# A change to a kernel

A Trainium2 kernel in Tile for eight cores. Each change is traced through the code before it is run; then its result is given, and at the end why.

## The inputs

From the reference program:

~~~python
kernel_name = 'mk_cond_resid_d2_seqx_r2_4a87ed'
_drawn_inputs = setup_float32
def setup_float32(seed: int=0):
    np.random.seed(seed)
    _w = jnp.asarray
    def _rec_inputs():
        import jax
        import jax.numpy as jnp
        _rk = jax.random.key(0)
        x = -0.000125 + 0.9999 * jax.random.normal(jax.random.fold_in(_rk, 1), (4, 1024, 512), jnp.float32)
        _lenS = 1024 - jax.random.randint(jax.random.fold_in(_rk, 7), (4,), 0, max(1, 1024 // 4) + 1, jnp.int32)
        _lenS2 = 1024 - jax.random.randint(jax.random.fold_in(_rk, 8), (4,), 0, max(1, 1024 // 4) + 1, jnp.int32)
        cond_1024 = 0.00513981 + 1.0024 * jax.random.normal(jax.random.fold_in(_rk, 11), (4, 512), jnp.float32)
        return (x, cond_1024)
    x, cond_1024 = _rec_inputs()
    def _L0_cond_setup():
        import jax, jax.numpy as jnp
        import numpy as np
        IN_FEATURES = 512
        OUT_FEATURES = 512
        BATCH = 32
        SEQ = 512
        EPS = 1e-08
        key = jax.random.key(0)
        k1, k2, k3 = jax.random.split(key, 3)
        Efou = jax.random.normal(k1, (BATCH, SEQ, IN_FEATURES), dtype=jnp.float32)
        y = jax.random.normal(k2, (BATCH, IN_FEATURES), dtype=jnp.float32)
        weight = jax.random.normal(k3, (IN_FEATURES, OUT_FEATURES), dtype=jnp.float32)
        return {'Efou': Efou, 'y': y, 'weight': weight}
    _L0_cond_all = _L0_cond_setup()
    _L0_cond_in = {k: v for k, v in _L0_cond_all.items() if k in ('weight',)}
    del _L0_cond_all
    def _L1_cond_setup():
        import jax, jax.numpy as jnp
        import numpy as np
        D, HS, HE, E, K = (512, 1024, 512, 8, 2)
        B, T = (4, 512)
        N_SHARED = 1
        key = jax.random.key(0)
        ks = jax.random.split(key, 9)
        g = lambda k, shape, s: jax.random.normal(k, shape, jnp.float32) * s
        return {'x': g(ks[0], (B, T, D), 1.0), 't_emb': g(ks[1], (B, D), 1.0), 'router_W': g(ks[2], (2 * D, E), 0.01), 'router_bias': jnp.zeros((E,), jnp.float32), 'w1': g(ks[3], (D, HS), 0.02), 'w3': g(ks[4], (D, HS), 0.02), 'w2': g(ks[5], (HS, D), 0.02), 'W1e': g(ks[6], (E, D, HE), 0.02), 'W2e': g(ks[7], (E, HE, D), 0.02)}
    _L1_cond_all = _L1_cond_setup()
    _L1_cond_in = {k: v for k, v in _L1_cond_all.items() if k in ('router_W', 'router_bias', 'w1', 'w3', 'w2', 'W1e', 'W2e')}
    del _L1_cond_all
    return {'x': x, 'cond_1024': cond_1024, 'L0_cond_weight': _L0_cond_in['weight'], 'L1_cond_router_W': _L1_cond_in['router_W'], 'L1_cond_router_bias': _L1_cond_in['router_bias'], 'L1_cond_w1': _L1_cond_in['w1'], 'L1_cond_w3': _L1_cond_in['w3'], 'L1_cond_w2': _L1_cond_in['w2'], 'L1_cond_W1e': _L1_cond_in['W1e'], 'L1_cond_W2e': _L1_cond_in['W2e']}
def setup_float32(seed=0):
    import zlib
    import numpy as np
    out = dict(_drawn_inputs(seed))
    spreads = {'L1_cond_router_bias': (0.0, 0.769)}
    factors = {'L1_cond_router_W': 19.985}
    for name, (base, spread) in spreads.items():
        noise = np.random.default_rng([zlib.crc32(name.encode()), seed]).standard_normal(out[name].shape)
        drawn = base * np.exp(spread * noise) if base else spread * noise
        out[name] = jnp.asarray(drawn.astype(out[name].dtype))
    for name, factor in factors.items():
        out[name] = (out[name] * factor).astype(out[name].dtype)
    return out
def setup_inputs():
    return {k: jnp.asarray(v).astype(jnp.bfloat16) for k, v in setup_float32(0).items()}
~~~

## The kernel

This version passes the check below.

~~~python
from contextlib import ExitStack
from concourse import bass, mybir
from concourse.libnrt import PhysicalAddress, get_dma_mask_from_physical, logical_to_physical_core_id
BF = mybir.dt.bfloat16
F32 = mybir.dt.float32
U32 = mybir.dt.uint32
I32 = mybir.dt.int32
ALU = mybir.AluOpType
ACTF = mybir.ActivationFunctionType
AX = mybir.AxisListType
T = 512
NT = 4
K = 4
MAXT = 15
BASET = 10
def input_shard_spec():
    return {
        "x": (("core_a", "core_b"), "hbm", None),
        "cond_1024": (("core_a", "core_b"), None),
    }
def kernel(tc, ins, outs):
    nc = tc.nc
    V = nc.vector
    x, cond = ins["x"], ins["cond_1024"]
    out = outs[0]
    W0d, W1d, W2d = ins["L0_cond_weight"], ins["L1_cond_W1e"], ins["L1_cond_W2e"]
    xd = nc.dram_tensor("x2_rows", [T, 512], BF)
    yd = nc.dram_tensor("y_rows", [MAXT * 128, 512], BF)
    with ExitStack() as es:
        C = es.enter_context(tc.sbuf_pool(name="const", bufs=1))
        W = es.enter_context(tc.sbuf_pool(name="work", bufs=2))
        S4 = es.enter_context(tc.sbuf_pool(name="silu", bufs=4))
        R = es.enter_context(tc.sbuf_pool(name="routed", bufs=3))
        PS = es.enter_context(tc.psum_pool(name="ps", bufs=2))
        PT = es.enter_context(tc.psum_pool(name="pt", bufs=2))
        PH = es.enter_context(tc.psum_pool(name="ph", bufs=2))
        PY = es.enter_context(tc.psum_pool(name="py", bufs=2))
        early = ExitStack()
        E = early.enter_context(tc.sbuf_pool(name="early", bufs=1))
        xn = E.tile([128, NT, 512], BF, name="xn")
        w0 = E.tile([128, K, 512], BF, name="w0")
        c4 = C.tile([4, 128], BF, name="c4")
        def load_w0(eng, j):
            eng.dma_start(out=w0[:, 2 * j:2 * j + 2, :],
                          in_=W0d[256 * j:256 * j + 256, :].rearrange("(k p) c -> p k c", p=128))
        nc.scalar.dma_start(out=c4[:], in_=cond[0, :].rearrange("(k p) -> k p", p=128))
        for j in range(2):
            nc.sync.dma_start(out=xn[:, 2 * j:2 * j + 2, :],
                              in_=x[0, 256 * j:256 * j + 256, :].rearrange("(i p) c -> p i c", p=128))
        load_w0(nc.scalar, 0)
        load_w0(nc.sync, 1)
        rw = C.tile([128, 8, 8], BF, name="rw")
        nc.sync.dma_start(out=rw[:], in_=ins["L1_cond_router_W"].rearrange("(k p) e -> p k e", p=128))
        rb = C.tile([128, 8], BF, name="rb")
        nc.sync.dma_start(out=rb[:], in_=ins["L1_cond_router_bias"][:].unsqueeze(0).to_broadcast([128, 8]))
        w1 = C.tile([128, K, 1024], BF, name="w1")
        w3 = C.tile([128, K, 1024], BF, name="w3")
        for j in range(2):
            c = slice(512 * j, 512 * j + 512)
            nc.sync.dma_start(out=w1[:, :, c], in_=ins["L1_cond_w1"][:, c].rearrange("(k p) c -> p k c", p=128))
            nc.sync.dma_start(out=w3[:, :, c], in_=ins["L1_cond_w3"][:, c].rearrange("(k p) c -> p k c", p=128))
        w2 = C.tile([128, 8, 512], BF, name="w2")
        nc.sync.dma_start(out=w2[:], in_=ins["L1_cond_w2"].rearrange("(k p) c -> p k c", p=128))
        ET = mybir.EngineType
        order = ExitStack()
        order.enter_context(tc.manual_schedule(engines={ET.PE, ET.DVE, ET.Activation, ET.Pool, ET.SP}))
        wz = C.tile([128, 512], BF, name="wz")
        V.memset(wz[:], 0.0)
        ones1 = C.tile([128, 1], BF, name="ones1")
        V.memset(ones1[:], 1.0)
        onesM = C.tile([128, 128], BF, name="onesM")
        V.memset(onesM[:], 1.0)
        mhalf = C.tile([128, K], F32, name="mhalf")
        V.memset(mhalf[:], -0.5)
        ident = C.tile([128, 128], BF, name="ident")
        nc.gpsimd.affine_select(out=ident[:], in_=onesM[:], pattern=[[1, 128]], compare_op=ALU.is_equal,
                                fill=0.0, base=0, channel_multiplier=-1)
        wu = PY.tile([128, 512], F32, name="py")
        for _ in range(6):
            nc.tensor.matmul(wu[:, :], wz[:, 0:128], wz[:, :], start=True, stop=True)
        dummy = C.tile([128, 1], F32, name="dummy")
        nc.scalar.activation(dummy[:], wz[:, 0:1], ACTF.Sigmoid)
        cps = PY.tile([128, K], BF, name="py")
        nc.tensor.transpose(cps[:, :], c4[:, :], ident[:4, :4])
        cT = C.tile([128, K], F32, name="cT")
        V.tensor_copy(cT[:], cps[:, :])
        ys = C.tile([128, K], F32, name="ys")
        V.tensor_scalar(out=ys[:], in0=cT[:], scalar1=float(512.0 ** -0.5), scalar2=None, op0=ALU.mult)
        xT = C.tile([128, K, T], BF, name="xT")
        we = E.tile([128, K, 512], BF, name="we")
        sq = E.tile([128, K, 512], BF, name="sq")
        tps = []
        for k in range(K):
            tp = (PT, PT, PS, PS)[k].tile([128, T], BF, name=("pt", "pt", "ps", "ps")[k])
            for i in range(NT):
                nc.tensor.transpose(tp[:, i * 128:(i + 1) * 128], xn[:, i, k * 128:(k + 1) * 128], ident[:])
            tps.append(tp)
        def make_we(k):
            V.tensor_scalar(out=we[:, k, :], in0=w0[:, k, :], scalar1=ys[:, k:k + 1], scalar2=None, op0=ALU.mult)
        V.tensor_copy(xT[:, 0, :], tps[0][:, :])
        nc.scalar.copy(xT[:, 1, :], tps[1][:, :])
        make_we(0)
        V.tensor_copy(xT[:, 2, :], tps[2][:, :])
        nc.scalar.copy(xT[:, 3, :], tps[3][:, :])
        for k in range(1, K):
            make_we(k)
        for k in range(K):
            if k % 2:
                V.tensor_tensor(out=sq[:, k, :], in0=we[:, k, :], in1=we[:, k, :], op=ALU.mult)
            else:
                nc.scalar.activation(sq[:, k, :], w0[:, k, :], ACTF.Square, scale=ys[:, k:k + 1])
        cB = C.tile([128, K, 128], BF, name="cB")
        for k in range(K):
            nc.gpsimd.tensor_copy(cB[:, k, :], cT[:, k:k + 1].to_broadcast([128, 128]))
        ps4 = [P.tile([128, T], F32, name=n) for P, n in ((PT, "pt"), (PT, "pt"), (PH, "ph"), (PH, "ph"))]
        vps = PY.tile([128, K], F32, name="py")
        for k in range(K):
            for o in range(K):
                nc.tensor.matmul(ps4[o][:, :], we[:, k, o * 128:(o + 1) * 128], xT[:, k, :], start=k == 0, stop=k == K - 1)
            if k == 1:
                for o in range(K):
                    for j in range(K):
                        nc.tensor.matmul(vps[:, o:o + 1], sq[:, j, o * 128:(o + 1) * 128], ones1[:, :], start=j == 0, stop=j == K - 1)
        ve = C.tile([128, K], F32, name="ve")
        V.tensor_scalar(out=ve[:], in0=vps[:, :], scalar1=1e-8, scalar2=None, op0=ALU.add)
        d = C.tile([128, K], F32, name="d")
        nc.gpsimd.tensor_tensor(out=d[:], in0=ve[:], in1=mhalf[:], op=ALU.pow)
        def iota(name, shape, pattern, base=0, cm=0, dt=F32):
            t = C.tile(shape, dt, name=name)
            nc.gpsimd.iota(t[:], pattern=pattern, base=base, channel_multiplier=cm,
                           allow_small_or_imprecise_dtypes=True)
            return t
        iota8 = iota("iota8", [128, 8], [[1, 8]])
        iotaS = iota("iotaS", [128, 128], [[1, 128]], base=1, dt=BF)
        tneg = iota("tneg", [128, MAXT], [[-128, MAXT]], base=1)
        iotaT = iota("iotaT", [1, MAXT], [[1, MAXT]])
        thr = iota("thr", [128, 8, 4], [[0, 8], [128, 4]])
        MV = C.tile([128, NT, 2], BF, name="MV")
        nc.gpsimd.iota(MV[:, :, 0:1], pattern=[[0, NT], [0, 1]], base=0, channel_multiplier=1,
                       allow_small_or_imprecise_dtypes=True)
        nc.gpsimd.iota(MV[:, :, 1:2], pattern=[[128, NT], [0, 1]], base=0, channel_multiplier=0,
                       allow_small_or_imprecise_dtypes=True)
        tri = C.tile([128, 128], BF, name="tri")
        nc.gpsimd.affine_select(out=tri[:], in_=onesM[:], pattern=[[1, 128]], compare_op=ALU.is_gt,
                                fill=0.0, base=0, channel_multiplier=-1)
        ut = C.tile([128, 8, 8], F32, name="ut")
        nc.gpsimd.memset(ut[:], 1.0)
        nc.gpsimd.affine_select(out=ut[:], in_=ut[:], pattern=[[1, 8], [-1, 8]], compare_op=ALU.is_ge,
                                fill=0.0, base=0, channel_multiplier=0)
        x2T = C.tile([128, K, T], BF, name="x2T")
        g = C.tile([128, 8, T], BF, name="g")
        sh = {}
        def shared_mm(h, w, pool, name, ks=range(K)):
            if (h, w) not in sh:
                sh[h, w] = pool.tile([128, T], F32, name=name)
            wt = w1 if w == 0 else w3
            for k in ks:
                nc.tensor.matmul(sh[h, w][:, :], wt[:, k, h * 128:(h + 1) * 128], x2T[:, k, :], start=k == 0, stop=k == K - 1)
        def shared_silu(h):
            sl = S4.tile([128, T], BF, name="sl")
            h3 = S4.tile([128, T], BF, name="h3")
            nc.scalar.activation(sl[:], sh[h, 0][:, :], ACTF.Silu)
            nc.scalar.copy(h3[:], sh[h, 1][:, :])
            return lambda: nc.gpsimd.tensor_tensor(out=g[:, h, :], in0=h3[:], in1=sl[:], op=ALU.mult)
        def half(n):
            h, w = divmod(n, 2)
            shared_mm(h, w, PS, "ps")
            if w == 0:
                th = W.tile([128, T], F32, name="th")
                sl = W.tile([128, T], BF, name="slt")
                nc.scalar.activation(th[:], sh[h, 0][:, :], ACTF.Tanh, scale=0.5)
                V.scalar_tensor_tensor(out=sl[:], in0=th[:], scalar=1.0, in1=sh[h, 0][:, :], op0=ALU.add, op1=ALU.mult)
                sh[h, 2] = sl
            else:
                V.scalar_tensor_tensor(out=g[:, h, :], in0=sh[h, 1][:, :], scalar=0.5, in1=sh[h, 2][:], op0=ALU.mult, op1=ALU.mult)
        x2n = C.tile([128, NT, 512], BF, name="x2n")
        lp = PY.tile([128, NT, 8], F32, name="py")
        for i in range(NT):
            for k in range(K):
                nc.tensor.matmul(lp[:, i, :], cB[:, k, :], rw[:, 4 + k, :], start=i == 0 and k == 0, stop=False)
        tpn = {}
        def trans(i, ks=range(K)):
            if i not in tpn:
                tpn[i] = PT.tile([128, 512], BF, name="pt")
            for k in ks:
                nc.tensor.transpose(tpn[i][:, k * 128:(k + 1) * 128], x2T[:, k, i * 128:(i + 1) * 128], ident[:])
        for o in range(K):
            V.scalar_tensor_tensor(out=x2T[:, o, :], in0=ps4[o][:, :], scalar=d[:, o:o + 1], in1=xT[:, o, :],
                                   op0=ALU.mult, op1=ALU.add)
            for i in range(NT):
                nc.tensor.matmul(lp[:, i, :], x2T[:, o, i * 128:(i + 1) * 128], rw[:, o, :], start=False, stop=o == K - 1 and i == NT - 1)
            shared_mm(0, 0, PS, "ps", [o])
            shared_mm(0, 1, PS, "ps", [o])
        s = C.tile([128, NT, 8], F32, name="s")
        nc.scalar.activation(s[:], lp[:, :, :], ACTF.Sigmoid)
        nc.scalar.activation(dummy[:], wz[:, 0:1], ACTF.Silu)
        trans(0)
        nc.scalar.copy(x2n[:, 0, :], tpn[0][:, :])
        trans(1)
        nc.scalar.copy(x2n[:, 1, :], tpn[1][:, :])
        shared_mm(1, 0, PH, "ph")
        mul = {0: shared_silu(0)}
        sel = C.tile([128, NT, 8], F32, name="sel")
        V.tensor_tensor(out=sel[:], in0=s[:], in1=rb[:].unsqueeze(1).to_broadcast([128, NT, 8]), op=ALU.add)
        m8 = C.tile([128, NT, 8], F32, name="m8")
        ix = C.tile([128, NT, 8], U32, name="ix")
        for i in range(NT):
            V.max(m8[:, i, :], sel[:, i, :])
        for i in range(NT):
            V.max_index(ix[:, i, :], m8[:, i, :], sel[:, i, :])
        OH = C.tile([128, 2, NT, 8], F32, name="OH")
        V.tensor_tensor(out=OH[:], in0=iota8[:].unsqueeze(1).unsqueeze(1).to_broadcast([128, 2, NT, 8]),
                        in1=ix[:, :, 0:2].rearrange("p i k -> p k i").unsqueeze(3).to_broadcast([128, 2, NT, 8]), op=ALU.is_equal)
        M = C.tile([128, NT, 8], BF, name="M")
        V.tensor_tensor(out=M[:], in0=OH[:, 0], in1=OH[:, 1], op=ALU.add)
        ct = PY.tile([128, 8], F32, name="py")
        rk = PY.tile([128, NT, 8], F32, name="py")
        for i in range(NT):
            nc.tensor.matmul(ct[:, :], onesM[:], M[:, i, :], start=i == 0, stop=i == NT - 1)
        for i in range(NT):
            nc.tensor.matmul(rk[:, i, :], tri[:], M[:, i, :], start=True, stop=i == 0)
            for j in range(i):
                nc.tensor.matmul(rk[:, i, :], onesM[:], M[:, j, :], start=False, stop=j == i - 1)
        trans(2)
        nc.scalar.copy(x2n[:, 2, :], tpn[2][:, :])
        trans(3)
        nc.scalar.copy(x2n[:, 3, :], tpn[3][:, :])
        for j in range(2):
            nc.sync.dma_start(out=xd[j * 256:j * 256 + 256, :].rearrange("(i p) c -> p i c", p=128),
                              in_=x2n[:, 2 * j:2 * j + 2, :])
        shared_mm(1, 1, PH, "ph")
        mul[1] = shared_silu(1)
        nv = C.tile([128, 2, 8], F32, name="nv")
        gt = C.tile([128, 8, 4], F32, name="gt")
        V.tensor_tensor(out=gt[:], in0=ct[:, :].unsqueeze(2).to_broadcast([128, 8, 4]), in1=thr[:], op=ALU.is_gt)
        V.tensor_scalar(out=nv[:, 1, :], in0=ct[:, :], scalar1=0.0, scalar2=None, op0=ALU.is_gt)
        V.reduce_sum(nv[:, 0, :], gt[:], axis=AX.X)
        cq = C.tile([128, 2, 8, 8], F32, name="cq")
        cum = C.tile([128, 2, 8], F32, name="cum")
        V.tensor_tensor(out=cq[:], in0=ut[:].unsqueeze(1).to_broadcast([128, 2, 8, 8]),
                        in1=nv[:].unsqueeze(2).to_broadcast([128, 2, 8, 8]), op=ALU.mult)
        V.reduce_sum(cum[:], cq[:], axis=AX.X)
        regs = C.tile([1, 16], I32, name="regs")
        rege = C.tile([1, 8], I32, name="rege")
        regn = C.tile([1, 2], I32, name="regn")
        le = C.tile([1, 8, 8], F32, name="le")
        V.tensor_tensor(out=le[:], in0=cum[0:1, 1, :].unsqueeze(1).to_broadcast([1, 8, 8]),
                        in1=iota8[0:1, :].unsqueeze(2).to_broadcast([1, 8, 8]), op=ALU.is_le)
        excl = C.tile([128, 8], F32, name="excl")
        V.tensor_tensor(out=excl[:], in0=cum[:, 0, :], in1=nv[:, 0, :], op=ALU.subtract)
        ea = C.tile([1, 8], F32, name="ea")
        V.reduce_sum(ea[:], le[:], axis=AX.X)
        spos = C.tile([128, NT, 8], F32, name="spos")
        V.scalar_tensor_tensor(out=spos[:], in0=excl[:].unsqueeze(1).to_broadcast([128, NT, 8]), scalar=128.0,
                               in1=rk[:, :, :], op0=ALU.mult, op1=ALU.add)
        V.tensor_scalar(out=rege[:], in0=ea[:], scalar1=7.0, scalar2=None, op0=ALU.min)
        sp2 = C.tile([128, 2, NT, 8], F32, name="sp2")
        V.tensor_tensor(out=sp2[:], in0=OH[:], in1=spos[:].unsqueeze(1).to_broadcast([128, 2, NT, 8]), op=ALU.mult)
        slot = C.tile([128, 2, NT], F32, name="slot")
        V.reduce_sum(slot[:], sp2[:], axis=AX.X)
        V.tensor_copy(regn[:], cum[0:1, :, 7])
        dp = C.tile([128, 2, NT, MAXT], F32, name="dp")
        V.tensor_tensor(out=dp[:], in0=slot[:].unsqueeze(3).to_broadcast([128, 2, NT, MAXT]),
                        in1=tneg[:].unsqueeze(1).unsqueeze(1).to_broadcast([128, 2, NT, MAXT]), op=ALU.add)
        hh = C.tile([128, 2, NT, MAXT], F32, name="hh")
        V.scalar_tensor_tensor(out=hh[:], in0=dp[:], scalar=128.0, in1=dp[:], op0=ALU.is_le, op1=ALU.mult)
        q = C.tile([128, NT, MAXT], F32, name="q")
        V.tensor_tensor(out=q[:], in0=hh[:, 0], in1=hh[:, 1], op=ALU.max)
        early.close()
        G = es.enter_context(tc.sbuf_pool(name="gathered", bufs=BASET))
        Ps, ips, idfs, xgs = {}, {}, {}, {}
        def onehot(t):
            Ps[t] = R.tile([128, NT, 128], BF, name="P")
            for i in range(NT):
                V.tensor_scalar(out=Ps[t][:, i, :], in0=iotaS[:], scalar1=q[:, i, t:t + 1], scalar2=None, op0=ALU.is_equal)
        def inverse(t):
            ips[t] = PH.tile([128, 2], F32, name="ph")
            for i in range(NT):
                nc.tensor.matmul(ips[t][:, :], Ps[t][:, i, :], MV[:, i, :], start=i == 0, stop=i == NT - 1)
        def gather(t):
            idfs[t] = R.tile([128, 1], F32, name="idf")
            V.reduce_sum(idfs[t][:], ips[t][:, :], axis=AX.X)
            idx = G.tile([128, 1], I32, name="idx")
            V.tensor_copy(idx[:], idfs[t][:])
            xgs[t] = G.tile([128, 512], BF, name="xg")
            nc.gpsimd.indirect_dma_start(xgs[t][:], None, xd[:, :], bass.IndirectOffsetOnAxis(ap=idx[:, :1], axis=0))
        W1s = C.tile([128, 8, K, 512], BF, name="W1s")
        W2s = C.tile([128, 8, K, 512], BF, name="W2s")
        nact = []
        def load_slot(a, w, t):
            src = rege[0:1, 0:1]
            if a:
                ra = C.tile([1, 1], I32, name=f"ra{a}{w}")
                V.scalar_tensor_tensor(out=ra[:], in0=idfs[t][0:1, :], scalar=0.0, in1=rege[:, a:a + 1],
                                       op0=ALU.mult, op1=ALU.add)
                src = ra[:]
                if not nact:
                    nact.append(nc.sync.value_load(regn[0:1, 1:2]))
            ev = nc.sync.value_load(src, min_val=0, max_val=7)
            kw = {"cond": nact[0] > a} if a else {}
            dst, dram = ((W1s, W1d), (W2s, W2d))[w]
            nc.sync.dma_start(out=dst[:, a], in_=dram[bass.ds(ev, 1)].rearrange("o (k p) c -> p (o k) c", p=128), **kw)
        st = {}
        def transposed(src, name):
            tp = PT.tile([128, K, 128], BF, name="pt")
            for k in range(K):
                nc.tensor.transpose(tp[:, k, :], src[:, k * 128:(k + 1) * 128], ident[:])
            dst = R.tile([128, K, 128], BF, name=name)
            V.tensor_copy(dst[:], tp[:, :, :])
            return dst
        def stage_a(t):
            if t:
                v = nc.tensor.value_load(regs[0:1, t:t + 1], min_val=0, max_val=min(t, 7))
                st[t] = [W1s[:, bass.ds(v, 1)], W2s[:, bass.ds(v, 1)]]
            else:
                st[t] = [W1s[:, 0:1], W2s[:, 0:1]]
            st[t].append(transposed(xgs[t], "xgT"))
        def stage_b(t):
            ph = PH.tile([128, 512], F32, name="ph")
            for k in range(K):
                nc.tensor.matmul(ph[:, :], st[t][2][:, k, :], st[t][0][:, :, k, :], start=k == 0, stop=k == K - 1)
            he = R.tile([128, 512], BF, name="he")
            nc.scalar.activation(he[:], ph[:, :], ACTF.Gelu)
            st[t].append(he)
        def stage_c(t):
            st[t].append(transposed(st[t][3], "heT"))
        def stage_d(t):
            py = PY.tile([128, 512], F32, name="py")
            for h in range(K):
                nc.tensor.matmul(py[:, :], st[t][4][:, h, :], st[t][1][:, :, h, :], start=h == 0, stop=h == K - 1)
            y = R.tile([128, 512], BF, name="y")
            nc.scalar.copy(y[:], py[:, :])
            nc.sync.dma_start(out=yd[t * 128:(t + 1) * 128, :], in_=y[:])
        def steady(t, t0, t1):
            stage_b(t)
            if t > t0:
                stage_d(t - 1)
            if t + 2 < t1:
                stage_a(t + 2)
            stage_c(t)
        nhalf = [8]
        def fill():
            half(nhalf[0])
            nhalf[0] += 1
        load_slot(0, 0, 0)
        load_slot(0, 1, 0)
        onehot(0)
        mul[0]()
        shared_mm(2, 0, PS, "ps")
        shared_mm(2, 1, PS, "ps")
        mul[2] = shared_silu(2)
        inverse(0)
        onehot(1)
        gather(0)
        shared_mm(3, 0, PS, "ps")
        inverse(1)
        shared_mm(3, 1, PS, "ps")
        mul[3] = shared_silu(3)
        nc.scalar.activation(dummy[:], wz[:, 0:1], ACTF.Gelu)
        onehot(2)
        gather(1)
        load_slot(1, 0, 1)
        inverse(2)
        onehot(3)
        gather(2)
        load_slot(1, 1, 2)
        inverse(3)
        stage_a(0)
        onehot(4)
        gather(3)
        load_slot(2, 0, 3)
        la = C.tile([1, MAXT, 8], F32, name="la")
        V.tensor_tensor(out=la[:], in0=cum[0:1, 0, :].unsqueeze(1).to_broadcast([1, MAXT, 8]),
                        in1=iotaT[:].unsqueeze(2).to_broadcast([1, MAXT, 8]), op=ALU.is_le)
        V.tensor_tensor(out=la[:], in0=la[:], in1=nv[0:1, 1, :].unsqueeze(1).to_broadcast([1, MAXT, 8]), op=ALU.mult)
        at = C.tile([1, MAXT], F32, name="at")
        V.reduce_sum(at[:], la[:], axis=AX.X)
        lasta = C.tile([1, 1], F32, name="lasta")
        V.tensor_scalar(out=lasta[:], in0=cum[0:1, 1, 7:8], scalar1=-1.0, scalar2=None, op0=ALU.add)
        V.tensor_scalar(out=regs[:, 0:MAXT], in0=at[:], scalar1=lasta[:], scalar2=None, op0=ALU.min)
        fill()
        inverse(4)
        onehot(5)
        gather(4)
        load_slot(2, 1, 4)
        stage_b(0)
        inverse(5)
        onehot(6)
        gather(5)
        load_slot(3, 0, 5)
        stage_a(1)
        inverse(6)
        onehot(7)
        gather(6)
        load_slot(3, 1, 6)
        stage_c(0)
        fill()
        inverse(7)
        onehot(8)
        gather(7)
        stage_b(1)
        inverse(8)
        onehot(9)
        gather(8)
        stage_d(0)
        stage_a(2)
        stage_c(1)
        inverse(9)
        gather(9)
        for a in range(4, 8):
            for w in range(2):
                load_slot(a, w, BASET - 1)
        for h in range(1, 4):
            mul[h]()
        sloti = C.tile([128, 2, NT], I32, name="sloti")
        V.tensor_copy(sloti[:], slot[:])
        stage_a(3)
        stage_b(2)
        stage_d(1)
        stage_a(4)
        stage_c(2)
        fill()
        for t in range(3, BASET):
            steady(t, 0, BASET)
        stage_d(BASET - 1)
        ntv = nc.values_load(regn[0:1, 0:1])
        with tc.If(ntv > BASET):
            for t in range(BASET, MAXT):
                onehot(t)
                inverse(t)
                gather(t)
            stage_a(BASET)
            stage_a(BASET + 1)
            for t in range(BASET, MAXT):
                steady(t, BASET, MAXT)
            stage_d(MAXT - 1)
        gq = C.tile([128, 2, NT, 8], F32, name="gq")
        V.tensor_tensor(out=gq[:], in0=OH[:], in1=s[:].unsqueeze(1).to_broadcast([128, 2, NT, 8]), op=ALU.mult)
        ss = C.tile([128, 2, NT], F32, name="ss")
        V.reduce_sum(ss[:], gq[:], axis=AX.X)
        dn = C.tile([128, NT], F32, name="dn")
        V.tensor_tensor(out=dn[:], in0=ss[:, 0], in1=ss[:, 1], op=ALU.add)
        ok = C.tile([128, NT], F32, name="ok")
        V.tensor_scalar(out=ok[:], in0=dn[:], scalar1=1e-9, scalar2=None, op0=ALU.is_gt)
        hf = C.tile([128, NT], F32, name="hf")
        V.tensor_scalar(out=hf[:], in0=ok[:], scalar1=-0.5, scalar2=0.5, op0=ALU.mult, op1=ALU.add)
        rc = C.tile([128, NT], F32, name="rc")
        V.tensor_scalar(out=rc[:], in0=dn[:], scalar1=1e-9, scalar2=None, op0=ALU.add)
        V.reciprocal(rc[:], rc[:])
        V.tensor_tensor(out=rc[:], in0=rc[:], in1=ok[:], op=ALU.mult)
        gate = C.tile([128, 2, NT], F32, name="gate")
        V.tensor_tensor(out=gate[:], in0=ss[:], in1=rc[:].unsqueeze(1).to_broadcast([128, 2, NT]), op=ALU.mult)
        V.tensor_tensor(out=gate[:], in0=gate[:], in1=hf[:].unsqueeze(1).to_broadcast([128, 2, NT]), op=ALU.add)
        V.tensor_scalar(out=gate[:], in0=gate[:], scalar1=1.0 / 3.0, scalar2=None, op0=ALU.mult)
        while nhalf[0] < 16:
            half(nhalf[0])
            nhalf[0] += 1
        mine = [C.tile([128, 512], BF, name=f"mine{i}") for i in range(NT)]
        every = [C.tile([128, 7, 512], BF, name=f"every{i}") for i in range(NT)]
        yc = {}
        for i in range(NT):
            for k in range(2):
                t = C.tile([128, 512], BF, name=f"yc{i}{k}")
                nc.gpsimd.indirect_dma_start(t[:], None, yd[:, :],
                                             bass.IndirectOffsetOnAxis(ap=sloti[:, k, i:i + 1], axis=0))
                yc[i, k] = t
        for i in range(NT):
            p = (PY if i % 2 else PS).tile([128, 512], F32, name="py" if i % 2 else "ps")
            for h in range(8):
                nc.tensor.matmul(p[:, :], g[:, h, i * 128:(i + 1) * 128], w2[:, h, :], start=h == 0, stop=h == 7)
            pre = W.tile([128, 512], F32, name="pre")
            V.scalar_tensor_tensor(out=pre[:], in0=yc[i, 0][:], scalar=gate[:, 0, i:i + 1], in1=x2n[:, i, :],
                                   op0=ALU.mult, op1=ALU.add)
            V.scalar_tensor_tensor(out=pre[:], in0=yc[i, 1][:], scalar=gate[:, 1, i:i + 1], in1=pre[:],
                                   op0=ALU.mult, op1=ALU.add)
            V.scalar_tensor_tensor(out=mine[i][:], in0=p[:, :], scalar=1.0 / 3.0, in1=pre[:],
                                   op0=ALU.mult, op1=ALU.add)
        order.close()
        ov = out[:, :, :].flatten().rearrange("(r i p c) -> i p r c", r=8, i=NT, p=128)
        with tc.collective(replica_groups=[list(range(8))], shared_outs=[e[:] for e in every], sems=NT) as cc:
            for arm in tc.SwitchCoreId([mybir.EngineType.Pool], n=128):
                rank = arm.logical % 8
                root = logical_to_physical_core_id(arm.logical - rank, arm.node_id_4, trn_type="TRN2")
                if rank:
                    to = PhysicalAddress.from_phys(root, arm.node_id_4)
                    mask = get_dma_mask_from_physical(arm.pa.phys, root)
                    for i in range(NT):
                        cc.remote_dma(every[i][:, rank - 1, :], mine[i][:], remote_sem=cc.sems[i], pid=to.pnc,
                                      routing_id=to.rid, dma_engine_mask=mask)
                else:
                    cc.wait_entry_barrier(synchronizes=[])
                    inc = 0
                    for r in range(1, 8):
                        src = logical_to_physical_core_id(arm.logical + r, arm.node_id_4, trn_type="TRN2")
                        inc += bin(get_dma_mask_from_physical(src, root)).count("1")
                    for i in range(NT):
                        cc.wait_inc(cc.sems[i], inc, acquire=[every[i][:]])
        pid = nc.sync.partition_id()
        with tc.If(pid == 0):
            for i in range(NT):
                nc.sync.dma_start(out=ov[i, :, 0, :], in_=mine[i][:])
                nc.sync.dma_start(out=ov[i, :, 1:8, :], in_=every[i][:])
~~~

## The check

Each version is built for the chip and then run in the instruction-level simulator with its race detector on. The run must end, and the outputs must be finite and agree with the reference within bounds. A version can fail by a data race, a semaphore race, a deadlock, NaN or inf, wrong values, a read of memory that it has not written, or a refusal by the build. The simulator fills memory that was never written with NaN and refuses most reads of bytes that still belong to an earlier tile. Tile gives a tile its slot at its first write; tiles of one tag take their slots in the order in which the code first writes them, while other ready work may be reordered; a deadlock over slots is found when the kernel is built.

## Change 1, to the kernel above

~~~diff
--- before.py
+++ after.py
@@ -25,11 +25,12 @@
     out = outs[0]
     W0d, W1d, W2d = ins["L0_cond_weight"], ins["L1_cond_W1e"], ins["L1_cond_W2e"]
     xd = nc.dram_tensor("x2_rows", [T, 512], BF)
-    yd = nc.dram_tensor("y_rows", [MAXT * 128, 512], BF)
+    yd = nc.dram_tensor("y_rows", [2 * T, 512], BF)
     with ExitStack() as es:
         C = es.enter_context(tc.sbuf_pool(name="const", bufs=1))
         W = es.enter_context(tc.sbuf_pool(name="work", bufs=2))
-        S4 = es.enter_context(tc.sbuf_pool(name="silu", bufs=4))
+        S4 = es.enter_context(tc.sbuf_pool(name="silu", bufs=5))
+        WR = es.enter_context(tc.sbuf_pool(name="w1ring", bufs=4))
         R = es.enter_context(tc.sbuf_pool(name="routed", bufs=3))
         PS = es.enter_context(tc.psum_pool(name="ps", bufs=2))
         PT = es.enter_context(tc.psum_pool(name="pt", bufs=2))
@@ -135,11 +136,10 @@
         tneg = iota("tneg", [128, MAXT], [[-128, MAXT]], base=1)
         iotaT = iota("iotaT", [1, MAXT], [[1, MAXT]])
         thr = iota("thr", [128, 8, 4], [[0, 8], [128, 4]])
-        MV = C.tile([128, NT, 2], BF, name="MV")
-        nc.gpsimd.iota(MV[:, :, 0:1], pattern=[[0, NT], [0, 1]], base=0, channel_multiplier=1,
-                       allow_small_or_imprecise_dtypes=True)
-        nc.gpsimd.iota(MV[:, :, 1:2], pattern=[[128, NT], [0, 1]], base=0, channel_multiplier=0,
-                       allow_small_or_imprecise_dtypes=True)
+        MV = C.tile([128, NT, MAXT, 4], BF, name="MV")
+        for j, step, base, cm in ((0, 0, 0, 1), (1, 128, 0, 0), (3, 0, -2048, 0)):
+            nc.gpsimd.iota(MV[:, :, :, j:j + 1], pattern=[[step, NT], [0, MAXT], [0, 1]], base=base,
+                           channel_multiplier=cm, allow_small_or_imprecise_dtypes=True)
         tri = C.tile([128, 128], BF, name="tri")
         nc.gpsimd.affine_select(out=tri[:], in_=onesM[:], pattern=[[1, 128]], compare_op=ALU.is_gt,
                                 fill=0.0, base=0, channel_multiplier=-1)
@@ -156,12 +156,17 @@
             wt = w1 if w == 0 else w3
             for k in ks:
                 nc.tensor.matmul(sh[h, w][:, :], wt[:, k, h * 128:(h + 1) * 128], x2T[:, k, :], start=k == 0, stop=k == K - 1)
-        def shared_silu(h):
-            sl = S4.tile([128, T], BF, name="sl")
+        def shared_sig(h):
+            sg = S4.tile([128, T], BF, name="sg")
+            h1 = S4.tile([128, T], BF, name="h1")
             h3 = S4.tile([128, T], BF, name="h3")
-            nc.scalar.activation(sl[:], sh[h, 0][:, :], ACTF.Silu)
+            nc.scalar.activation(sg[:], sh[h, 0][:, :], ACTF.Sigmoid)
+            nc.scalar.copy(h1[:], sh[h, 0][:, :])
             nc.scalar.copy(h3[:], sh[h, 1][:, :])
-            return lambda: nc.gpsimd.tensor_tensor(out=g[:, h, :], in0=h3[:], in1=sl[:], op=ALU.mult)
+            def product():
+                V.tensor_tensor(out=h1[:], in0=h1[:], in1=sg[:], op=ALU.mult)
+                V.tensor_tensor(out=g[:, h, :], in0=h1[:], in1=h3[:], op=ALU.mult)
+            return product
         def half(n):
             h, w = divmod(n, 2)
             shared_mm(h, w, PS, "ps")
@@ -193,13 +198,12 @@
             shared_mm(0, 1, PS, "ps", [o])
         s = C.tile([128, NT, 8], F32, name="s")
         nc.scalar.activation(s[:], lp[:, :, :], ACTF.Sigmoid)
-        nc.scalar.activation(dummy[:], wz[:, 0:1], ACTF.Silu)
         trans(0)
         nc.scalar.copy(x2n[:, 0, :], tpn[0][:, :])
         trans(1)
         nc.scalar.copy(x2n[:, 1, :], tpn[1][:, :])
         shared_mm(1, 0, PH, "ph")
-        mul = {0: shared_silu(0)}
+        mul = {0: shared_sig(0)}
         sel = C.tile([128, NT, 8], F32, name="sel")
         V.tensor_tensor(out=sel[:], in0=s[:], in1=rb[:].unsqueeze(1).to_broadcast([128, NT, 8]), op=ALU.add)
         m8 = C.tile([128, NT, 8], F32, name="m8")
@@ -229,7 +233,7 @@
             nc.sync.dma_start(out=xd[j * 256:j * 256 + 256, :].rearrange("(i p) c -> p i c", p=128),
                               in_=x2n[:, 2 * j:2 * j + 2, :])
         shared_mm(1, 1, PH, "ph")
-        mul[1] = shared_silu(1)
+        mul[1] = shared_sig(1)
         nv = C.tile([128, 2, 8], F32, name="nv")
         gt = C.tile([128, 8, 4], F32, name="gt")
         V.tensor_tensor(out=gt[:], in0=ct[:, :].unsqueeze(2).to_broadcast([128, 8, 4]), in1=thr[:], op=ALU.is_gt)
@@ -240,6 +244,12 @@
         V.tensor_tensor(out=cq[:], in0=ut[:].unsqueeze(1).to_broadcast([128, 2, 8, 8]),
                         in1=nv[:].unsqueeze(2).to_broadcast([128, 2, 8, 8]), op=ALU.mult)
         V.reduce_sum(cum[:], cq[:], axis=AX.X)
+        regx = C.tile([1, MAXT], I32, name="regx")
+        la = C.tile([1, 2, MAXT, 8], F32, name="la")
+        nc.gpsimd.tensor_tensor(out=la[:, 0], in0=cum[0:1, 0, :].unsqueeze(1).to_broadcast([1, MAXT, 8]),
+                                in1=iotaT[:].unsqueeze(2).to_broadcast([1, MAXT, 8]), op=ALU.is_le)
+        nc.gpsimd.tensor_tensor(out=la[:, 1], in0=la[:, 0], in1=nv[0:1, 1, :].unsqueeze(1).to_broadcast([1, MAXT, 8]),
+                                op=ALU.mult)
         regs = C.tile([1, 16], I32, name="regs")
         rege = C.tile([1, 8], I32, name="rege")
         regn = C.tile([1, 2], I32, name="regn")
@@ -259,11 +269,18 @@
         slot = C.tile([128, 2, NT], F32, name="slot")
         V.reduce_sum(slot[:], sp2[:], axis=AX.X)
         V.tensor_copy(regn[:], cum[0:1, :, 7])
+        at = C.tile([1, 2, MAXT], F32, name="at")
+        V.reduce_sum(at[:], la[:], axis=AX.X)
+        lasta = C.tile([1, 1], F32, name="lasta")
+        nc.gpsimd.tensor_scalar(out=lasta[:], in0=cum[0:1, 1, 7:8], scalar1=-1.0, scalar2=None, op0=ALU.add)
+        nc.gpsimd.tensor_scalar(out=regx[:], in0=at[:, 0], scalar1=7.0, scalar2=None, op0=ALU.min)
+        nc.gpsimd.tensor_scalar(out=regs[:, 0:MAXT], in0=at[:, 1], scalar1=lasta[:], scalar2=None, op0=ALU.min)
         dp = C.tile([128, 2, NT, MAXT], F32, name="dp")
         V.tensor_tensor(out=dp[:], in0=slot[:].unsqueeze(3).to_broadcast([128, 2, NT, MAXT]),
                         in1=tneg[:].unsqueeze(1).unsqueeze(1).to_broadcast([128, 2, NT, MAXT]), op=ALU.add)
         hh = C.tile([128, 2, NT, MAXT], F32, name="hh")
         V.scalar_tensor_tensor(out=hh[:], in0=dp[:], scalar=128.0, in1=dp[:], op0=ALU.is_le, op1=ALU.mult)
+        V.tensor_scalar(out=MV[:, :, :, 2], in0=hh[:, 1], scalar1=0.0, scalar2=512.0, op0=ALU.is_gt, op1=ALU.mult)
         q = C.tile([128, NT, MAXT], F32, name="q")
         V.tensor_tensor(out=q[:], in0=hh[:, 0], in1=hh[:, 1], op=ALU.max)
         early.close()
@@ -274,32 +291,39 @@
             for i in range(NT):
                 V.tensor_scalar(out=Ps[t][:, i, :], in0=iotaS[:], scalar1=q[:, i, t:t + 1], scalar2=None, op0=ALU.is_equal)
         def inverse(t):
-            ips[t] = PH.tile([128, 2], F32, name="ph")
+            ips[t] = PY.tile([128, 4], F32, name="py")
             for i in range(NT):
-                nc.tensor.matmul(ips[t][:, :], Ps[t][:, i, :], MV[:, i, :], start=i == 0, stop=i == NT - 1)
+                nc.tensor.matmul(ips[t][:, :], Ps[t][:, i, :], MV[:, i, t, :], start=i == 0, stop=i == NT - 1)
         def gather(t):
             idfs[t] = R.tile([128, 1], F32, name="idf")
-            V.reduce_sum(idfs[t][:], ips[t][:, :], axis=AX.X)
+            V.reduce_sum(idfs[t][:], ips[t][:, 0:2], axis=AX.X)
             idx = G.tile([128, 1], I32, name="idx")
             V.tensor_copy(idx[:], idfs[t][:])
             xgs[t] = G.tile([128, 512], BF, name="xg")
             nc.gpsimd.indirect_dma_start(xgs[t][:], None, xd[:, :], bass.IndirectOffsetOnAxis(ap=idx[:, :1], axis=0))
-        W1s = C.tile([128, 8, K, 512], BF, name="W1s")
+        def scatter_index(t):
+            sums = R.tile([128, 1], F32, name="sums")
+            V.reduce_sum(sums[:], ips[t][:, :], axis=AX.X)
+            dsts[t] = G.tile([128, 1], I32, name="dst")
+            V.tensor_scalar(out=dsts[t][:], in0=sums[:], scalar1=2048.0, scalar2=None, op0=ALU.add)
         W2s = C.tile([128, 8, K, 512], BF, name="W2s")
-        nact = []
-        def load_slot(a, w, t):
-            src = rege[0:1, 0:1]
-            if a:
-                ra = C.tile([1, 1], I32, name=f"ra{a}{w}")
-                V.scalar_tensor_tensor(out=ra[:], in0=idfs[t][0:1, :], scalar=0.0, in1=rege[:, a:a + 1],
-                                       op0=ALU.mult, op1=ALU.add)
-                src = ra[:]
-                if not nact:
-                    nact.append(nc.sync.value_load(regn[0:1, 1:2]))
+        nact, W1t, dsts = [], {}, {}
+        def behind(reg, t):
+            ra = R.tile([1, 1], I32, name="ra")
+            V.scalar_tensor_tensor(out=ra[:], in0=idfs[t][0:1, :], scalar=0.0, in1=reg, op0=ALU.mult, op1=ALU.add)
+            return ra[:]
+        def fetch(dst, dram, src, **kw):
             ev = nc.sync.value_load(src, min_val=0, max_val=7)
-            kw = {"cond": nact[0] > a} if a else {}
-            dst, dram = ((W1s, W1d), (W2s, W2d))[w]
-            nc.sync.dma_start(out=dst[:, a], in_=dram[bass.ds(ev, 1)].rearrange("o (k p) c -> p (o k) c", p=128), **kw)
+            nc.sync.dma_start(out=dst, in_=dram[bass.ds(ev, 1)].rearrange("o (k p) c -> p (o k) c", p=128), **kw)
+        def load_w1(t, after=None):
+            W1t[t] = WR.tile([128, K, 512], BF, name="W1t")
+            src = rege[0:1, 0:1] if t == 0 else regx[0:1, t:t + 1]
+            fetch(W1t[t][:], W1d, src if after is None else behind(src, after))
+        def load_w2(a, after=None):
+            if a and not nact:
+                nact.append(nc.sync.value_load(regn[0:1, 1:2]))
+            src = rege[0:1, a:a + 1]
+            fetch(W2s[:, a], W2d, src if after is None else behind(src, after), **({"cond": nact[0] > a} if a else {}))
         st = {}
         def transposed(src, name):
             tp = PT.tile([128, K, 128], BF, name="pt")
@@ -311,129 +335,117 @@
         def stage_a(t):
             if t:
                 v = nc.tensor.value_load(regs[0:1, t:t + 1], min_val=0, max_val=min(t, 7))
-                st[t] = [W1s[:, bass.ds(v, 1)], W2s[:, bass.ds(v, 1)]]
+                st[t] = [W2s[:, bass.ds(v, 1)]]
             else:
-                st[t] = [W1s[:, 0:1], W2s[:, 0:1]]
+                st[t] = [W2s[:, 0:1]]
             st[t].append(transposed(xgs[t], "xgT"))
         def stage_b(t):
-            ph = PH.tile([128, 512], F32, name="ph")
-            for k in range(K):
-                nc.tensor.matmul(ph[:, :], st[t][2][:, k, :], st[t][0][:, :, k, :], start=k == 0, stop=k == K - 1)
-            he = R.tile([128, 512], BF, name="he")
-            nc.scalar.activation(he[:], ph[:, :], ACTF.Gelu)
+            ph = PH.tile([128, K, 128], F32, name="ph")
+            for h in range(K):
+                for k in range(K):
+                    nc.tensor.matmul(ph[:, h, :], W1t[t][:, k, h * 128:(h + 1) * 128], st[t][1][:, k, :],
+                                     start=k == 0, stop=k == K - 1)
+            he = R.tile([128, K, 128], BF, name="he")
+            nc.scalar.activation(he[:], ph[:, :, :], ACTF.Gelu)
             st[t].append(he)
-        def stage_c(t):
-            st[t].append(transposed(st[t][3], "heT"))
         def stage_d(t):
             py = PY.tile([128, 512], F32, name="py")
             for h in range(K):
-                nc.tensor.matmul(py[:, :], st[t][4][:, h, :], st[t][1][:, :, h, :], start=h == 0, stop=h == K - 1)
+                nc.tensor.matmul(py[:, :], st[t][2][:, h, :], st[t][0][:, :, h, :], start=h == 0, stop=h == K - 1)
             y = R.tile([128, 512], BF, name="y")
             nc.scalar.copy(y[:], py[:, :])
-            nc.sync.dma_start(out=yd[t * 128:(t + 1) * 128, :], in_=y[:])
+            nc.gpsimd.indirect_dma_start(yd[:, :], bass.IndirectOffsetOnAxis(ap=dsts[t][:, :1], axis=0), y[:], None,
+                                         bounds_check=2 * T - 1, oob_is_err=False)
         def steady(t, t0, t1):
             stage_b(t)
             if t > t0:
                 stage_d(t - 1)
             if t + 2 < t1:
                 stage_a(t + 2)
-            stage_c(t)
-        nhalf = [8]
+        nhalf = [10]
         def fill():
             half(nhalf[0])
             nhalf[0] += 1
-        load_slot(0, 0, 0)
-        load_slot(0, 1, 0)
+        load_w1(0)
+        load_w2(0)
         onehot(0)
-        mul[0]()
         shared_mm(2, 0, PS, "ps")
         shared_mm(2, 1, PS, "ps")
-        mul[2] = shared_silu(2)
+        mul[2] = shared_sig(2)
         inverse(0)
         onehot(1)
         gather(0)
-        shared_mm(3, 0, PS, "ps")
+        shared_mm(3, 0, PH, "ph")
         inverse(1)
-        shared_mm(3, 1, PS, "ps")
-        mul[3] = shared_silu(3)
-        nc.scalar.activation(dummy[:], wz[:, 0:1], ACTF.Gelu)
         onehot(2)
         gather(1)
-        load_slot(1, 0, 1)
+        load_w1(1, 1)
+        scatter_index(0)
+        shared_mm(3, 1, PH, "ph")
+        mul[3] = shared_sig(3)
         inverse(2)
         onehot(3)
         gather(2)
-        load_slot(1, 1, 2)
+        load_w2(1, 2)
+        scatter_index(1)
+        shared_mm(4, 0, PS, "ps")
         inverse(3)
-        stage_a(0)
         onehot(4)
         gather(3)
-        load_slot(2, 0, 3)
-        la = C.tile([1, MAXT, 8], F32, name="la")
-        V.tensor_tensor(out=la[:], in0=cum[0:1, 0, :].unsqueeze(1).to_broadcast([1, MAXT, 8]),
-                        in1=iotaT[:].unsqueeze(2).to_broadcast([1, MAXT, 8]), op=ALU.is_le)
-        V.tensor_tensor(out=la[:], in0=la[:], in1=nv[0:1, 1, :].unsqueeze(1).to_broadcast([1, MAXT, 8]), op=ALU.mult)
-        at = C.tile([1, MAXT], F32, name="at")
-        V.reduce_sum(at[:], la[:], axis=AX.X)
-        lasta = C.tile([1, 1], F32, name="lasta")
-        V.tensor_scalar(out=lasta[:], in0=cum[0:1, 1, 7:8], scalar1=-1.0, scalar2=None, op0=ALU.add)
-        V.tensor_scalar(out=regs[:, 0:MAXT], in0=at[:], scalar1=lasta[:], scalar2=None, op0=ALU.min)
-        fill()
+        load_w1(2, 3)
+        scatter_index(2)
+        shared_mm(4, 1, PS, "ps")
+        mul[4] = shared_sig(4)
+        nc.scalar.activation(dummy[:], wz[:, 0:1], ACTF.Gelu)
         inverse(4)
         onehot(5)
         gather(4)
-        load_slot(2, 1, 4)
-        stage_b(0)
+        load_w2(2, 4)
+        scatter_index(3)
+        stage_a(0)
+        fill()
         inverse(5)
         onehot(6)
         gather(5)
-        load_slot(3, 0, 5)
+        load_w1(3, 5)
+        scatter_index(4)
+        stage_b(0)
         stage_a(1)
         inverse(6)
         onehot(7)
         gather(6)
-        load_slot(3, 1, 6)
-        stage_c(0)
+        load_w2(3, 6)
+        scatter_index(5)
         fill()
         inverse(7)
         onehot(8)
         gather(7)
+        scatter_index(6)
         stage_b(1)
+        stage_a(2)
         inverse(8)
         onehot(9)
         gather(8)
-        stage_d(0)
-        stage_a(2)
-        stage_c(1)
+        scatter_index(7)
         inverse(9)
         gather(9)
-        for a in range(4, 8):
-            for w in range(2):
-                load_slot(a, w, BASET - 1)
-        for h in range(1, 4):
-            mul[h]()
-        sloti = C.tile([128, 2, NT], I32, name="sloti")
-        V.tensor_copy(sloti[:], slot[:])
+        scatter_index(8)
+        scatter_index(9)
+        for t in range(4, BASET):
+            load_w1(t)
+            if t < 8:
+                load_w2(t)
+        stage_d(0)
+        fill()
+        stage_b(2)
         stage_a(3)
-        stage_b(2)
+        mul[0]()
         stage_d(1)
+        fill()
+        stage_b(3)
         stage_a(4)
-        stage_c(2)
-        fill()
-        for t in range(3, BASET):
-            steady(t, 0, BASET)
-        stage_d(BASET - 1)
-        ntv = nc.values_load(regn[0:1, 0:1])
-        with tc.If(ntv > BASET):
-            for t in range(BASET, MAXT):
-                onehot(t)
-                inverse(t)
-                gather(t)
-            stage_a(BASET)
-            stage_a(BASET + 1)
-            for t in range(BASET, MAXT):
-                steady(t, BASET, MAXT)
-            stage_d(MAXT - 1)
+        mul[1]()
+        stage_d(2)
         gq = C.tile([128, 2, NT, 8], F32, name="gq")
         V.tensor_tensor(out=gq[:], in0=OH[:], in1=s[:].unsqueeze(1).to_broadcast([128, 2, NT, 8]), op=ALU.mult)
         ss = C.tile([128, 2, NT], F32, name="ss")
@@ -452,26 +464,43 @@
         V.tensor_tensor(out=gate[:], in0=ss[:], in1=rc[:].unsqueeze(1).to_broadcast([128, 2, NT]), op=ALU.mult)
         V.tensor_tensor(out=gate[:], in0=gate[:], in1=hf[:].unsqueeze(1).to_broadcast([128, 2, NT]), op=ALU.add)
         V.tensor_scalar(out=gate[:], in0=gate[:], scalar1=1.0 / 3.0, scalar2=None, op0=ALU.mult)
+        for t in range(4, BASET):
+            if t - 2 in mul:
+                mul[t - 2]()
+            steady(t, 0, BASET)
+            if t == 4:
+                stage_a(5)
+        stage_d(BASET - 1)
+        ntv = nc.values_load(regn[0:1, 0:1])
+        with tc.If(ntv > BASET):
+            for t in range(BASET, MAXT):
+                load_w1(t)
+                onehot(t)
+                inverse(t)
+                gather(t)
+                scatter_index(t)
+            stage_a(BASET)
+            stage_a(BASET + 1)
+            for t in range(BASET, MAXT):
+                steady(t, BASET, MAXT)
+            stage_d(MAXT - 1)
         while nhalf[0] < 16:
             half(nhalf[0])
             nhalf[0] += 1
         mine = [C.tile([128, 512], BF, name=f"mine{i}") for i in range(NT)]
         every = [C.tile([128, 7, 512], BF, name=f"every{i}") for i in range(NT)]
-        yc = {}
-        for i in range(NT):
-            for k in range(2):
-                t = C.tile([128, 512], BF, name=f"yc{i}{k}")
-                nc.gpsimd.indirect_dma_start(t[:], None, yd[:, :],
-                                             bass.IndirectOffsetOnAxis(ap=sloti[:, k, i:i + 1], axis=0))
-                yc[i, k] = t
+        yc = []
+        for i in range(NT):
+            yc.append(C.tile([128, 2, 512], BF, name=f"yc{i}"))
+            nc.sync.dma_start(out=yc[i][:], in_=yd[:, :].rearrange("(k i p) c -> i p k c", k=2, i=NT)[i])
         for i in range(NT):
             p = (PY if i % 2 else PS).tile([128, 512], F32, name="py" if i % 2 else "ps")
             for h in range(8):
                 nc.tensor.matmul(p[:, :], g[:, h, i * 128:(i + 1) * 128], w2[:, h, :], start=h == 0, stop=h == 7)
             pre = W.tile([128, 512], F32, name="pre")
-            V.scalar_tensor_tensor(out=pre[:], in0=yc[i, 0][:], scalar=gate[:, 0, i:i + 1], in1=x2n[:, i, :],
+            V.scalar_tensor_tensor(out=pre[:], in0=yc[i][:, 0, :], scalar=gate[:, 0, i:i + 1], in1=x2n[:, i, :],
                                    op0=ALU.mult, op1=ALU.add)
-            V.scalar_tensor_tensor(out=pre[:], in0=yc[i, 1][:], scalar=gate[:, 1, i:i + 1], in1=pre[:],
+            V.scalar_tensor_tensor(out=pre[:], in0=yc[i][:, 1, :], scalar=gate[:, 1, i:i + 1], in1=pre[:],
                                    op0=ALU.mult, op1=ALU.add)
             V.scalar_tensor_tensor(out=mine[i][:], in0=p[:, :], scalar=1.0 / 3.0, in1=pre[:],
                                    op0=ALU.mult, op1=ALU.add)
~~~

### Trace

1. The diff, in order.
 - `yd` shrinks to 1024 rows. `S4` gets 5 slots, and a new pool `WR` has 4 slots.
 - `MV` becomes [128,4,15,4], with columns 0, 1, 3 from iota and column 2 from Vector.
 - `shared_silu` becomes `shared_sig` (tags `sg`, `h1`, `h3`), with its products on Vector.
 - `regx`, `la`, `at`, `lasta` and `regs` are computed earlier, partly on Pool.
 - `inverse` moves from `ph` to `py`. `scatter_index` adds `sums` and `dst`.
 - `W1s` is replaced by ring tiles `W1t`; loads go through `load_w1`, `load_w2` and `behind` (tag `ra`).
 - `stage_b` produces the hidden layer transposed, and `stage_c` is gone. `stage_d` scatters from Pool.
 - The issue sequence is redone, the gate moves up, the If body gains loads and indices, and `yc` becomes four plain loads.

2. MV and the index. For tile t, `hh[:,1]` is dp when dp <= 128. It is therefore positive (1..128) only if the token's second choice lies in tile t, negative for earlier tiles and 0 for later ones. Column 2 is thus 512 or 0. The output view `MV[:, :, :, 2]` is [128,4,15], as is `hh[:,1]`. A filled row sums to p + 128i + 512k - 2048, and adding 2048 gives 0..1023. An empty row sums to 0 and gives 2048. The constants 512, -2048 and 0..127 are exact in bf16, and PSUM is fp32. `gather` sums only `0:2`, so an empty row reads token 0.

3. Could a token sit in a tile with both choices, mixing column 2? The two choices are different experts, and each expert starts on a tile boundary (`excl` times 128). They never share a tile.

4. Scatter. Index 2048 exceeds `bounds_check=2 * T - 1` = 1023 with `oob_is_err=False`, so empty rows are dropped. Live indices are unique, as indirect scatter requires. Every (k, i, p) has one slot in 15 tiles, or in 10 when the If is skipped, so all 1024 rows are written. The read `"(k i p) c -> i p k c"` matches 512k + 128i + p. Scatter completion against the SP load of `yd` is a tracked DRAM dependency on the same tensor, which the earlier `yd` write and gather also had.

5. Registers. `la[:,0]` counts experts with cum <= t, which is the expert index of tile t, and 8 is capped to 7 in `regx`. `la[:,1]` keeps active experts only and `regs` caps at `lasta`, as before. `at` is [1,2,15] from [1,2,15,8]. All Pool operands here (`cum`, `iotaT`, `nv`, `la`, `at`, `lasta`, `regx`, `regs`) are in SBUF, so Pool's lack of a PSUM path is not touched. Vector's `at` waits for Pool's `la`, which needs only `cum`, `iotaT` and `nv`: no circle.

6. W2 slots. `load_w2` runs for 0, 1, 2, 3 and then 4..7. `cond nact > a` loads every active slot, and `regs` names at most `lasta`. No unwritten slot is read.

7. PY slots (2). `ct` is read by `gt` and `nv`, and `rk` by `spos`, both before `inverse(0)`. `inverse(2)` follows `scatter_index(0)`, `inverse(3)` follows `scatter_index(1)`, and so on to `inverse(9)` after `scatter_index(7)`. `stage_d(0)` follows `scatter_index(9)`. In the If, each `inverse` is followed by its own readers. No cycle.

8. PH and PS. `sh[1,*]` are read by `shared_sig(1)` before `shared_mm(3,0,PH)`, and `sh[3,*]` before `stage_b(0)`. `sh[2,*]` are read before `shared_mm(4,0,PS)`. Halves start at 10: 10, 11, 12, 13 by `fill`, then 14 and 15. Heads 0..4 have `mul[0]`, `mul[1]` and the loop's 2, 3, 4 at t = 4, 5, 6. So `g` is complete.

9. `stage_b` in one bank: [128,4,128] fp32 is 2048 bytes. Each h group runs k = 0..3 to its end before the next start clears the bits. The bits are cleared, not the data, as the Trainium skill's PSUM page states, so finished columns survive. lhsT is W1 [in, hidden h] and rhs is xgT [in, token]; the result is hidden by token, the lhsT that `stage_d` needs. `st[t]` is [W2, xgT, he], and the indices 1, 2, 0 agree.

10. Ring. `W1t[0..3]` take free slots. `load_w1(4)` and `(5)` need `stage_b(0)` and `(1)`, earlier in the code. `load_w1(6)` needs `stage_b(2)`, later in the code. Does SP block something PE needs before `stage_b(2)`? PE has `stage_d(0)` and `fill` first, which use W2 slot 0 and `w1`. `load_w1(7)` needs `stage_b(3)`, in front of which stands `stage_d(1)`.

11. `stage_d(1)` reads `W2s[:, bass.ds(v, 1)]` with v bounded by `max_val=min(t, 7)` = 1. If that bound limits the dependency, slots 0..1 were loaded long before. `stage_d(4)` needs slot 4, behind `load_w1(4)`; `stage_d(5)` slot 5, behind `stage_b(1)`; `stage_d(6)` slot 6, behind `stage_b(2)`; `stage_d(7)` slot 7, behind `stage_b(3)`. All close. If the whole of `W2s` counted, `stage_d(1)` would wait for `load_w2(7)`, behind `load_w1(7)`, behind `stage_b(3)`: a circle. How the range is tracked is not printed; the t-dependent bound would serve no purpose otherwise.

12. In the If, `load_w1(10..13)` reuse tiles 6..9. `load_w1(14)` waits for `stage_b(10)`, later in the block, and no later SP instruction there is needed by PE. Other engines proceed.

13. R and G. `xgT` has 3 slots. At t = 4, `stage_a(6)` precedes `stage_a(5)`; live are 6 and 5, then 7. `stage_a(8)` follows `stage_b(6)`. `he` peaks at 3. `y` waits for its scatter. `ra` slots are freed by SP loads issued before SP meets a ring wait. `dst` and `idx` 10 reuse slots of finished tile 0. `S4` has five tiles per tag in five slots.

14. Space. `W1s` gives back 32 KiB and `WR` takes 16. `S4` goes from 8 to 15 KiB, and `heT` returns 3. The total falls.

15. Precision. sigmoid, h1 and h3 are rounded to bf16 before two products, a slight loss against a bf16 Silu.

16. Weighing. Indices, coverage, layouts and slots close. The riskiest access is the ring write `W1t[6..9]` on SP ahead of its releasing `stage_b`, combined with the dynamic read of `W2s`. The line `max_val=min(t, 7)` closes it. The forecast is a pass, with a build-time deadlock as the remaining danger.

Verdict before the run: it passes the check (chance of passing: 76 in 100).

### Result

The version was refused by the build.

~~~text
AssertionError: tensor_tensor on nc.gpsimd: is_le with in0 dt.float32, in1 dt.float32 and out dt.float32 has no Pool-engine datapath: with a floating-point out the Pool engine runs only pow, or add, subtract and mult on floating-point inputs (neuron-cc: NCC_IBIR766 "the Pool engine only supports pow/add/subtract/mult for float TensorTensor", or NCC_IXCG966 / NCC_IXCG083 when in0 is a 32- or 64-bit integer); use nc.vector.tensor_tensor
~~~

## Trying a fix

The build refuses a `tensor_tensor` on `nc.gpsimd` with `is_le`, where `in0`, `in1` and `out` are all float32. The message allows Pool only pow, add, subtract and mult for such an operation. The line is the one that writes `la[:, 0]` from `cum` and `iotaT`; `la`, `cum` and `iotaT` are F32. Change 1 moved this comparison from Vector to Pool. Step 5 checked the memory of the Pool operands, but not the operation. The repair has to put the comparison on an engine that runs it, and the message names `nc.vector.tensor_tensor`, as the code before the change had it. Of the other printed Pool `tensor_tensor` calls, `la[:, 1]` is a float mult and `d` is pow, both allowed. The three new Pool `tensor_scalar` lines are not the form named, so they stay.

~~~diff
--- before.py
+++ after.py
@@ -247,6 +247,6 @@
         regx = C.tile([1, MAXT], I32, name="regx")
         la = C.tile([1, 2, MAXT, 8], F32, name="la")
-        nc.gpsimd.tensor_tensor(out=la[:, 0], in0=cum[0:1, 0, :].unsqueeze(1).to_broadcast([1, MAXT, 8]),
-                                in1=iotaT[:].unsqueeze(2).to_broadcast([1, MAXT, 8]), op=ALU.is_le)
+        V.tensor_tensor(out=la[:, 0], in0=cum[0:1, 0, :].unsqueeze(1).to_broadcast([1, MAXT, 8]),
+                        in1=iotaT[:].unsqueeze(2).to_broadcast([1, MAXT, 8]), op=ALU.is_le)
         nc.gpsimd.tensor_tensor(out=la[:, 1], in0=la[:, 0], in1=nv[0:1, 1, :].unsqueeze(1).to_broadcast([1, MAXT, 8]),
                                 op=ALU.mult)
~~~

Vector ran this comparison before the change, with the same operands. It now stands after `cum` on Vector and before the Pool mult, which `at` awaits, so no circle arises and no space is added. The refusal stopped the build early, so later faults may have been hidden: Pool's `min` with an int32 output, or a deadlock between the `W1t` ring and the dynamic read of `W2s`. These are open but look less likely than a pass. Chance of passing: 66 in 100.

The patched version passed the check.

The run confirms that moving the one comparison clears the refusal. It also bears out the three Pool `tensor_scalar` lines and the ring with `W2s`, which were left as they stood. The patched version was not run on a chip. The patch cures the fault and adds no wait beyond the data's own. It gives up the Pool placement of this comparison, which now takes its turn in Vector's order. The printed lines show no other place to mend.

## Why change 1 failed

What decides is the rule of the build's own message: on Pool, a `tensor_tensor` with a floating-point output is restricted to a short list of operators, and a comparison is not on it. Before the change the comparison stood on Vector, and the Pool `tensor_tensor` calls were the `pow` into `d` and the `mult` into `g`, so no line came up against the rule.

On a chip. The build refuses this version, so no program exists and nothing reaches a chip.

The trace in hindsight. Step 5 went wrong. It cleared the added Pool calls because their operands "are in SBUF, so Pool's lack of a PSUM path is not touched". Memory was tested, while the legality of the operator for the engine and dtype was assumed. The rule was not printed before the run, but the change of engine was: the diff removed the Vector form and added the Pool form. Every other Pool `tensor_tensor` in either version used `pow` or `mult`, so the code gave no precedent for a comparison there.

Step 2 is slightly off: dp is 0, not negative, for a slot that is the last row of the preceding tile. `is_gt` with 0.0 gives 0 there too, so the conclusion holds.

Step 11 left a possible circle through `W2s` open, and step 16 kept a deadlock as the main danger. The patched version keeps the `W2s` reads and the ring loads unchanged and passed, so that circle does not exist in the check.

Step 13 overcounts `he`: in code order each `stage_b` from the third on comes after the `stage_d` that frees an older tile, so at most two are live. Three slots still suffice.

To carry over. When an elementwise instruction moves from Vector to Pool, check its operator against the output and input dtypes as well as the memory of its operands: a `tensor_tensor` comparison with a float output is refused there, while `pow`, and `add`, `subtract` and `mult` on float inputs, are allowed.
